# A change to a kernel

A Trainium2 kernel in raw Bass. Each change is traced through the code before it is run; then its result is given, and at the end why.

## The inputs

The reference program's inputs, by name, type and shape:

~~~text
r_dense_features: float32 [2048, 128]
ids: int32 [2048, 26]
tbl_0: float32 [1250, 128]
tbl_1: float32 [12500, 128]
tbl_2: float32 [1250, 128]
tbl_3: float32 [1250, 128]
tbl_4: float32 [125000, 128]
tbl_5: float32 [1250, 128]
tbl_6: float32 [1000, 128]
tbl_7: float32 [1000, 128]
tbl_8: float32 [1250, 128]
tbl_9: float32 [1000, 128]
tbl_10: float32 [12500, 128]
tbl_11: float32 [12500, 128]
tbl_12: float32 [1000, 128]
tbl_13: float32 [1250, 128]
tbl_14: float32 [1000, 128]
tbl_15: float32 [1000, 128]
tbl_16: float32 [1250, 128]
tbl_17: float32 [1000, 128]
tbl_18: float32 [1000, 128]
tbl_19: float32 [1250, 128]
tbl_20: float32 [1000, 128]
tbl_21: float32 [1000, 128]
tbl_22: float32 [12500, 128]
tbl_23: float32 [1250, 128]
tbl_24: float32 [12500, 128]
tbl_25: float32 [12500, 128]
W_top1: float32 [479, 512]
b_top1: float32 [512]
W_top2: float32 [512, 256]
b_top2: float32 [256]
W_top3: float32 [256, 1]
~~~

## The kernel

This version passes the check below. Parts that the changes do not touch are left out, as marked.

~~~python
import concourse.bass as bass
from concourse import mybir
from contextlib import ExitStack
BATCH = 2048
DIM = 128
TABLE_ROWS = [1250, 12500, 1250, 1250, 125000, 1250, 1000, 1000, 1250, 1000, 12500, 12500, 1000,
              1250, 1000, 1000, 1250, 1000, 1000, 1250, 1000, 1000, 12500, 1250, 12500, 12500]
N_TABLES = len(TABLE_ROWS)
FEATURES = N_TABLES + 1
HIDDEN1 = 512
HIDDEN2 = 256
TILE = 128
N_TILES = BATCH // TILE
SLOTS = 2
# ... lines 15 to 21 stand in the diff
N_GATHERED = len(GATHERED_TABLES)
TABLE_ORDER = GATHERED_TABLES + ONEHOT_TABLES
SPLIT = N_GATHERED + 1
OH_ROWS = 8
OH_PARTS = SMALL // OH_ROWS
OH_HALVES = 1
HALF_ROWS = OH_ROWS // OH_HALVES
HALVES = N_ONEHOT * OH_HALVES
ONEHOT_BUFS = 3
EARLY_TABLES = 3
LOAD_PARTS = 112
# ... lines 33 to 48 stand in the diff
          (3, 1, 0), (15, 1, 69), (18, 1, 102),
          (6, 2, 0), (9, 2, 60), (21, 2, 111)]
KT_BLOCKS = [[m for m in BLOCKS if m[1] == kt] for kt in range(PAIR_KT)]
BLOCKS.sort()
KT_ROWS = [127, 126, 126, 128]
BIAS_ROW = 126
KT1 = PAIR_KT + 1
# ... lines 56 to 61 stand in the diff
    place = [0] + [t + 1 for t in TABLE_ORDER]
    i, j = sorted((place[f], place[g + 1]))
    return i * (2 * FEATURES - i - 1) // 2 + j - i - 1
def batch_slot(n):
    slot = n % EMB_SLOTS
    return slot, sum(BATCH_SIZES[k % T_BATCHES] for k in range(slot, n + 1, EMB_SLOTS))
def bank_uses(bank, n):
# ... lines 69 to 75 stand in the diff
    ALU = mybir.AluOpType
    ACT = mybir.ActivationFunctionType
    ids_v = ids.rearrange("(p t) f -> p (t f)", t=N_TILES)
    out_v = out.rearrange("(p t) o -> p (t o)", t=N_TILES)
    ctx = ExitStack()
    with ctx:
        def sb(name, shape, dt=fp32):
            return ctx.enter_context(nc.sbuf_tensor(name, shape, dt))
        def pb(name, shape):
            return ctx.enter_context(nc.psum_tensor(name, shape, fp32))
        def sem(name):
            return ctx.enter_context(nc.semaphore(name))
        def over(name, shape):
            with nc.sbuf_tensor(name + "_raw", shape, fp32) as raw:
                pass
            return raw, sb(name + "_low", shape, fp32r)
        def under(name, shape):
            return ctx2.enter_context(nc.sbuf_tensor(name, shape, fp32))
        ids_all = sb("ids_all", [128, N_TILES, N_GATHERED], i32)
        with nc.sbuf_tensor("ids_by_table", [128, GCOLS], i32) as ids_by_table:
# ... lines 96 to 107 stand in the diff
        row_id = sb("row_id", [128, OH_ROWS])
        x1 = sb("x1", [128, KT1, GCOLS])
        x1_high = sb("x1_high", [128, KT1, GCOLS], fp32r)
        x1_low = sb("x1_low", [128, KT1, GCOLS], fp32r)
        h1_high = sb("h1_high", [128, M1, GCOLS], fp32r)
        h1_low = sb("h1_low", [128, M1, GCOLS], fp32r)
        h2 = sb("h2", [128, M2, GCOLS])
        y = sb("y", [128, N_TILES])
        w1_high = sb("w1_high", [128, KT1, HIDDEN1], fp32r)
        w1_raw, w1_low = over("w1", [128, KT1, HIDDEN1])
        w2_high = sb("w2_high", [128, M1, HIDDEN2], fp32r)
        w2_raw, w2_low = over("w2", [128, M1, HIDDEN2])
        w3_sb = sb("w3_sb", [128, M2])
        b2_sb = sb("b2_sb", [128, M2])
        ident = sb("ident", [128, 128])
        ident_r = sb("ident_r", [128, 128], fp32r)
        onehot = sb("onehot", [128, ONEHOT_BUFS, HALF_ROWS, GCOLS], fp32r)
        ps_t = [pb(f"ps_t{i}", [128, PER_BANK * TILE]) for i in range(2)]
        ps_g = [pb(f"ps_g{i}", [128, CHUNK, 128]) for i in range(2)]
# ... lines 127 to 130 left out
        gathered = [sem(f"gathered{i}") for i in range(EMB_SLOTS)]
        dense_loaded = sem("dense_loaded")
        dense_copied = sem("dense_copied")
# ... lines 134 to 139 left out
        setup_done = sem("setup_done")
        ids_casted = sem("ids_casted")
        table_loaded = [sem(f"table_loaded{i}") for i in range(N_ONEHOT)]
# ... lines 143 to 146 left out
        weights_high_made = sem("weights_high_made")
        weights_low_made = sem("weights_low_made")
        ids_spread = sem("ids_spread")
        onehot_made = sem("onehot_made")
        onehot_used = sem("onehot_used")
        products_copied = sem("products_copied")
        transposed = sem("transposed")
# ... lines 154 to 161 stand in the diff
        h1_high_made = sem("h1_high_made")
        h1_low_made = sem("h1_low_made")
        h2_made = sem("h2_made")
        h2_copied = sem("h2_copied")
        y_made = sem("y_made")
        y_copied = sem("y_copied")
        last_weights_loaded = sem("last_weights_loaded")
        last_x1_packed = [sem(f"last_x1_packed{kt}") for kt in range(PAIR_KT)]
        last_h1_made = sem("last_h1_made")
        last_h1_even = sem("last_h1_even")
        last_h1_odd = sem("last_h1_odd")
        last_h2_made = sem("last_h2_made")
# ... lines 174 to 198 stand in the diff
        last_h2_banks = [ps_g[1][:, m * CHUNK // 2, :] for m in range(M2)]
        last_y = ps_g[0][:, 0, 0:SLOTS]
        table_banks = [ps_g[1][0:OH_PARTS, h * CHUNK // 2:(h + 1) * CHUNK // 2, :].rearrange("p k n -> p (k n)")
                       for h in range(2)]
        table_halves = [slice(h * PER_BANK * TILE, (h + 1) * PER_BANK * TILE) for h in range(2)]
        weights = [(w1.rearrange("(k p) n -> p k n", p=128), w1_raw, w1_high, w1_low),
                   (w2.rearrange("(k p) n -> p k n", p=128), w2_raw, w2_high, w2_low)]
        WEIGHT_PARTS = [(0, k, k + 1) for k in range(KT1)] + [(1, k, k + 2) for k in range(0, M1, 2)]
        def weight_bank(n):
            w, first, last = WEIGHT_PARTS[n]
            return ps_m[n % 2][:, :].rearrange("p (k n) -> p k n", k=last - first)
        block = ctx.enter_context(nc.Block())
        @block.sync
        def _(sp):
            sp.dma_start(ids_all[:, :, :].rearrange("p t f -> p (t f)"), ids_v).then_inc(ids_loaded, 16)
            for i in range(N_ONEHOT):
                src = tables[ONEHOT_TABLES[i]].rearrange("(p k) d -> p (k d)", k=OH_ROWS)
                for p in (slice(0, LOAD_PARTS), slice(LOAD_PARTS, OH_PARTS)):
# ... lines 217 to 253 stand in the diff
        @block.gpsimd
        def _(pool):
            pool.memset(ident[:, :], 0.0).then_inc(ident_ready, 1)
            pool.wait_ge(ident_ready, 1)
            pool.affine_select(out=ident[:, :], in_=ident[:, :], compare_op=ALU.not_equal, fill=1.0,
                               base=0, pattern=[[-1, 128]], channel_multiplier=1).then_inc(ident_ready, 1)
            pool.iota(row_id_int[:, :], pattern=[[1, OH_ROWS]], base=0, channel_multiplier=OH_ROWS)\
                .then_inc(row_ids_made, 1)
            pool.wait_ge(ids_loaded, 16)
            for t in range(N_TILES):
                for i in range(T_BATCHES):
                    n = t * T_BATCHES + i
                    slot, _ = batch_slot(n)
                    if n >= EMB_SLOTS:
                        pool.wait_ge(transposed, n - EMB_SLOTS + 1)
                    for k in range(BATCH_SIZES[i]):
                        f = i * PER_BANK + k
                        pool.indirect_dma_start(
# ... lines 272 to 285 stand in the diff
                row = i * GROUPS + q
                nc.tensor.matmul(ps_m[i % 2][:, 0:GCOLS], ident_r[:, row:row + 1].to_broadcast([128, 128]),
                                 ids_cast[:, :], start=True, stop=True).then_inc(ids_spread, 1)
            def onehot_product(q, i):
                if q == 0:
                    pe.wait_ge(table_high_made, i + 1)
# ... lines 292 to 301 stand in the diff
                    for k in range(HALF_ROWS):
                        r = h * HALF_ROWS + k
                        for part in (table_high, table_low):
                            last = nc.tensor.matmul(
                                onehot_rows(q, i, 1), part[:, i, r * DIM:(r + 1) * DIM],
                                onehot[0:OH_PARTS, half % ONEHOT_BUFS, k, :],
                                start=(r == 0 and part is table_high),
                                stop=(r == OH_ROWS - 1 and part is table_low))
                    last.then_inc(onehot_used, 1)
                if i + 3 < N_ONEHOT:
                    pe.wait_ge(onehot_made, q * HALVES + (i + 2) * OH_HALVES)
                    spread_ids(q, i + 3)
            def transpose_batch(q, b, i):
                n = (SLOTS * q + b) * T_BATCHES + i
                slot, count = batch_slot(n)
                pe.wait_ge(gathered[slot], 16 * count)
                if n >= 2:
                    pe.wait_ge(bank_copied[n % 2], bank_uses(n % 2, n))
                for k in range(BATCH_SIZES[i]):
                    last = nc.tensor.transpose(ps_t[n % 2][:, k * TILE:(k + 1) * TILE], emb[:, slot, k, :], ident[:, :])
                last.then_inc(transposed, 1)
            def products_and_transposes(q):
                for i in range(N_ONEHOT):
                    onehot_product(q, i)
                    for k in batches_after(i):
                        transpose_batch(q, 0, k)
            def features_ready(q, b):
                for bank in range(2):
# ... lines 330 to 355 stand in the diff
                    pe.wait_ge(weights_high_made, len(WEIGHT_PARTS))
                    pe.wait_ge(weights_low_made, len(WEIGHT_PARTS))
            def layer1(u, m):
                if m == 1 and u > 0:
                    pe.wait_ge(y_copied, u)
                if m >= 2:
                    pe.wait_ge(h1_low_made, M1 * u + m - 1)
                for kt in range(KT1):
                    n = KT_ROWS[kt]
                    w = slice(m * 128, (m + 1) * 128)
                    last = split_products(h_bank(m), w1_high[0:n, kt, w], w1_low[0:n, kt, w],
                                          x1_high[0:n, kt, :], x1_low[0:n, kt, :], kt == 0, kt == KT1 - 1)
                last.then_inc(h1_made, 1)
            def layer2(u):
                def products(m, kts):
                    w = slice(m * 128, (m + 1) * 128)
                    for kt in kts:
                        last = split_products(h_bank(m), w2_high[:, kt, w], w2_low[:, kt, w],
                                              h1_high[:, kt, :], h1_low[:, kt, :], kt == 0, kt == M1 - 1)
                    return last
# ... lines 376 to 381 left out
            def layer3(u):
# ... lines 383 to 385 left out
                for b in range(SLOTS):
                    for kt in range(M2):
                        last = nc.tensor.matmul(ps_y[:, b:b + 1], h2[:, kt, tile_cols(b)], w3_sb[:, kt:kt + 1],
                                                start=(kt == 0), stop=(kt == M2 - 1))
                last.then_inc(y_made, 1)
            def last_layer1(b, kts):
                for kt in kts:
                    if kt < PAIR_KT and b == 1:
                        pe.wait_ge(last_x1_packed[kt], 16 * len(KT_BLOCKS[kt]))
                    n = KT_ROWS[kt]
                    for m in range(M1):
                        last = nc.tensor.matmul(last_h1_banks[m], w1_last[0:n, kt, m * 128:(m + 1) * 128],
                                                x1[0:n, kt, tile_cols(b)], start=(kt == PAIR_KT), stop=(kt == PAIR_KT - 1))
                        if kt == PAIR_KT - 1:
                            last.then_inc(last_h1_made, 1)
            def last_layer2(b):
                for kt in range(M1):
                    if b == 0:
                        pe.wait_ge(last_h1_odd, kt + 1)
                    elif kt % 2 == 0:
# ... lines 406 to 408 left out
                    for m in range(M2):
                        last = nc.tensor.matmul(last_h2_banks[m], w2_last[:, kt, m * 128:(m + 1) * 128],
                                                h1_last[:, kt, tile_cols(b)], start=(kt == 0), stop=(kt == M1 - 1))
                        if kt == M1 - 1:
                            last.then_inc(last_h2_made, 1)
            def last_layer3(b):
                pe.wait_ge(last_h2_even, b + 1)
                pe.wait_ge(last_h2_odd, b + 1)
                for kt in range(M2):
                    last = nc.tensor.matmul(last_y[:, b:b + 1], h2[:, kt, tile_cols(b)], w3_sb[:, kt:kt + 1],
                                            start=(kt == 0), stop=(kt == M2 - 1))
                return last
            def first_tile(q):
                products_and_transposes(q)
                if q > 1:
                    layer3(q - 2)
                transpose_batch(q, 1, 0)
                features_ready(q, 0)
                for c in range(CHUNKS):
# ... lines 428 to 434 stand in the diff
            pe.wait_ge(onehot_made, OH_HALVES)
            spread_ids(0, 2)
            for q in range(LAST):
                first_tile(q)
                if q > 0:
                    x1_ready(q - 1)
                for m in range(M1):
                    if q > 0:
                        layer1(q - 1, m)
                    if 2 + m < T_BATCHES:
# ... lines 445 to 448 left out
                for c in range(CHUNKS):
                    gram_chunk(q, 1, c)
# ... lines 451 to 457 left out
                    if c == 2:
                        pe.wait_ge(onehot_made, (q + 1) * HALVES + OH_HALVES)
                        spread_ids(q + 1, 2)
            first_tile(LAST)
            x1_ready(LAST - 1)
            for m in range(M1):
                layer1(LAST - 1, m)
                if m == 1:
                    transpose_batch(LAST, 1, 2)
            layer2(LAST - 1)
            transpose_batch(LAST, 1, 3)
# ... lines 469 to 475 stand in the diff
            last_layer1(0, [PAIR_KT] + list(range(PAIR_KT)))
            pe.wait_ge(last_h1_odd, M1)
# ... lines 478 to 486 stand in the diff
            last_layer1(1, range(PAIR_KT))
            last_layer2(1)
            last_layer3(1).then_inc(y_made, 1)
        @block.vector
        def _(dve):
            def make_half(q, i, h):
                half = q * HALVES + i * OH_HALVES + h
                dve.wait_ge(ids_spread, N_ONEHOT * q + i + 1)
                if half >= ONEHOT_BUFS:
                    dve.wait_ge(onehot_used, half - ONEHOT_BUFS + 1)
                shape = [128, HALF_ROWS, GCOLS]
                rows = row_id[:, h * HALF_ROWS:(h + 1) * HALF_ROWS]
                nc.vector.tensor_tensor(
                    onehot[:, half % ONEHOT_BUFS, :, :], ps_m[i % 2][:, 0:GCOLS].unsqueeze(1).to_broadcast(shape),
                    rows.unsqueeze(2).to_broadcast(shape), ALU.is_equal).then_inc(onehot_made, 1)
            def make_halves(q, first, last):
                for n in range(first, last):
# ... lines 504 to 522 stand in the diff
                nc.vector.tensor_sub(x1_low[:, PAIR_KT, :], x1[:, PAIR_KT, :],
                                     x1_high[:, PAIR_KT, :].bitcast(fp32)).then_inc(dense_low, 1)
            def split_h1(u, m):
                dve.wait_ge(h1_high_made, M1 * u + m + 1)
                nc.vector.scalar_tensor_tensor(
                    h1_low[:, m, :], h_bank(m), 0.0, h1_high[:, m, :].bitcast(fp32),
                    op0=ALU.max, op1=ALU.subtract).then_inc(h1_low_made, 1)
            def split_weights(n):
                w, first, last = WEIGHT_PARTS[n]
                dve.wait_ge(weights_high_made, n + 1)
                _, _, high, low = weights[w]
                k = slice(first, last)
                nc.vector.tensor_sub(low[:, k, :], weight_bank(n), high[:, k, :].bitcast(fp32))\
# ... lines 536 to 542 stand in the diff
            dve.wait_ge(ids_by_table_loaded, 16)
            nc.vector.tensor_copy(ids_cast[:, :], ids_by_table[:, :]).then_inc(ids_casted, 1)
            dve.wait_ge(row_ids_cast, 1)
            make_halves(0, 0, OH_HALVES)
            for i in range(N_ONEHOT):
                for h, part in enumerate(table_halves):
                    dve.wait_ge(table_in_bank[h], i + 1)
                    nc.vector.tensor_sub(table_low[:, i, part], table_banks[h],
                                         table_high[:, i, part].bitcast(fp32)).then_inc(table_low_made, 1)
                if i + 1 < N_ONEHOT:
                    make_halves(0, (i + 1) * OH_HALVES, (i + 2) * OH_HALVES)
# ... lines 554 to 565 stand in the diff
                if q == 0:
                    split_weights(0)
                for m in range(M1):
                    if q > 0:
                        split_h1(q - 1, m)
                    if 2 + m < T_BATCHES:
                        copy_transposes(q, 2 + m)
                    if q == 0:
                        split_weights(m + 1)
# ... lines 575 to 587 stand in the diff
                    copy_transposes(LAST, 2)
            def last_relu1(b, m):
                dve.wait_ge(last_h1_made, b * M1 + m + 1)
                nc.vector.tensor_scalar(h1_last[:, m, tile_cols(b)], last_h1_banks[m], 0.0, None, op0=ALU.max)\
                    .then_inc(last_h1_odd, 1)
            copy_transposes(LAST, 3)
            for m in range(M1):
# ... lines 595 to 601 stand in the diff
                    for m in range(1, M1, 2):
                        last_relu1(b, m)
                dve.wait_ge(last_h2_made, b * M2 + 2)
                nc.vector.tensor_scalar(h2[:, 1, tile_cols(b)], last_h2_banks[1], b2_sb[:, 1:2], 0.0,
                                        op0=ALU.add, op1=ALU.max).then_inc(last_h2_odd, 1)
        @block.scalar
        def _(act):
            act.dma_start(ids_by_table[:, :], ids_t).then_inc(ids_by_table_loaded, 16)
            act.dma_start(x1[:, PAIR_KT, :], dense_t[:, 0:GCOLS]).then_inc(dense_loaded, 16)
            with nc.allow_non_contiguous_dma(reason="512 values, once"):
                act.dma_start(b2_sb[:, :], b2.rearrange("(m p) -> p m", p=128)).then_inc(vectors_loaded, 16)
                act.dma_start(w3_sb[:, :], w3.rearrange("(m p) o -> p (m o)", p=128)).then_inc(vectors_loaded, 16)
            def split_table(i):
                act.wait_ge(table_loaded[i], 32)
                nc.scalar.activation(table_high[:, i, :], table_raw[:, i, :], ACT.Copy)\
                    .then_inc(table_high_made, 1)
                for h, part in enumerate(table_halves):
                    if i > 0:
                        act.wait_ge(table_low_made, 2 * (i - 1) + h + 1)
                    nc.scalar.activation(table_banks[h], table_raw[:, i, part], ACT.Copy)\
                        .then_inc(table_in_bank[h], 1)
# ... lines 623 to 660 stand in the diff
            def relu1(u):
                for m in range(M1):
                    act.wait_ge(h1_made, M1 * u + m + 1)
                    nc.scalar.activation(h1_high[:, m, :], h_bank(m), ACT.Relu).then_inc(h1_high_made, 1)
            def relu2(u):
                for m in range(M2):
                    act.wait_ge(h2_made, M2 * u + m + 1)
                    nc.scalar.activation(h2[:, m, :], h_bank(m), ACT.Relu, bias=b2_sb[:, m:m + 1])\
                        .then_inc(h2_copied, 1)
            def copy_scores(u):
                act.wait_ge(y_made, u + 1)
                nc.scalar.activation(y[:, SLOTS * u:SLOTS * (u + 1)], ps_y, ACT.Copy).then_inc(y_copied, 1)
            def split_weights(n):
                w, first, last = WEIGHT_PARTS[n]
                act.wait_ge(weights_loaded[w], 16)
                _, raw, high, _ = weights[w]
                k = slice(first, last)
                if n < 2:
                    act.wait_ge(onehot_made, HALVES)
                else:
                    act.wait_ge(weights_low_made, n - 1)
                nc.scalar.activation(weight_bank(n), raw[:, k, :], ACT.Copy)
                nc.scalar.activation(high[:, k, :], raw[:, k, :], ACT.Copy)\
                    .then_inc(weights_high_made, 1)
# ... lines 685 to 696 stand in the diff
                if q == 0:
                    for n in range(len(WEIGHT_PARTS)):
                        split_weights(n)
                else:
                    relu1(q - 1)
                split_dense()
                if q == 1:
                    act.wait_ge(vectors_loaded, 32)
                if q > 0:
                    relu2(q - 1)
                for c in range(CHUNKS):
                    copy_gram(q, 1, c)
# ... lines 709 to 723 stand in the diff
                    nc.scalar.activation(h1_last[:, m, tile_cols(b)], last_h1_banks[m], ACT.Relu)\
                        .then_inc(last_h1_even, 1)
                act.wait_ge(last_h2_made, b * M2 + 1)
                nc.scalar.activation(h2[:, 0, tile_cols(b)], last_h2_banks[0], ACT.Relu, bias=b2_sb[:, 0:1])\
                    .then_inc(last_h2_even, 1)
            act.wait_ge(y_made, GROUPS)
            nc.scalar.activation(y[:, SLOTS * LAST:], last_y, ACT.Copy).then_inc(y_copied, 1)
def w1_rows(a, b1, np):
    rows = np.zeros((KT1, 128, HIDDEN1), a.dtype)
    for f0, kt, row in BLOCKS:
        n, g = block_size(f0)
        for f in range(f0, f0 + n):
            for k in range(f, PAIR_G):
                rows[kt, row + (f - f0) * g + k - f0] = a[pair_row(f, k)]
    rows[0, BIAS_ROW] = b1
    rows[PAIR_KT] = a[FEATURES * (FEATURES - 1) // 2:]
    return rows.reshape(KT1 * 128, HIDDEN1)
def kernel(**inputs):
    import numpy as _np
    import concourse.bacc as _bacc
    from concourse import mybir as _mybir
    from concourse.bass_utils import run_bass_kernel_spmd as _run
# ... lines 746 to 752 stand in the diff
    arrays, args = {}, {}
    for name in names:
        a = inputs[name]
        if name == "ids":
            a = a[:, GATHERED_TABLES]
        if name == "W_top1":
            a = w1_rows(_np.asarray(a), _np.asarray(inputs["b_top1"]), _np)
        a = _np.ascontiguousarray(a)
# ... lines 761 to 767 stand in the diff
~~~

## The check

Each version is built for the chip and then run in the instruction-level simulator with its race detector on. The run must end, and the outputs must be finite and agree with the reference within bounds. A version can fail by a data race, a semaphore race, a deadlock, NaN or inf, wrong values, a read of memory that it has not written, or a refusal by the build. The simulator fills memory that was never written with NaN and refuses most reads of bytes that still belong to an earlier tile.

## Change 1, to the kernel above

~~~diff
--- before.py
+++ after.py
@@ -15,7 +15,7 @@
 GROUPS = N_TILES // SLOTS
 GCOLS = SLOTS * TILE
 LAST = GROUPS - 1
-N_ONEHOT = 8
+N_ONEHOT = 9
 SMALL = min(TABLE_ROWS)
 ONEHOT_TABLES = [f for f in range(N_TABLES) if TABLE_ROWS[f] == SMALL][:N_ONEHOT]
 GATHERED_TABLES = [f for f in range(N_TABLES) if f not in ONEHOT_TABLES]
@@ -33,16 +33,17 @@
 PER_BANK = 512 // TILE
 BATCH_SIZES = [min(PER_BANK, N_GATHERED - i) for i in range(0, N_GATHERED, PER_BANK)]
 T_BATCHES = len(BATCH_SIZES)
-EMB_SLOTS = 6
-ROWS = 32
-PACK = 128 // ROWS
+EMB_SLOTS = 8
+PACK = 4
 GMM = TILE // PACK
 CHUNK = 8
 CHUNKS = GMM // CHUNK
 PAIR_G = FEATURES - 1
+GRAM_M = PACK * PAIR_G
+ROWS = 32
+LAST_M = (PACK - 1) * ROWS + PAIR_G
 PER_GRAM = CHUNK * 128 // GCOLS
-GRAM_M = (PACK - 1) * ROWS + PAIR_G
-DVE_CLASS = PACK - 1
+COPIES = -(-N_ONEHOT // 2)
 BLOCK = 3
 PAIR_KT = 3
 BLOCKS = [(0, 0, 0), (12, 0, 78), (24, 0, 120),
@@ -56,6 +57,8 @@
 M1 = HIDDEN1 // 128
 M2 = HIDDEN2 // 128
 N_MOVES = len(BLOCKS)
+STORES = [(0, 12), (12, PAIR_G - 12)]
+N_STORES = PACK * len(STORES)
 def block_size(f):
     return min(BLOCK, PAIR_G - f), PAIR_G - f
 def pair_row(f, g):
@@ -69,7 +72,7 @@
     return len(range(bank, n, 2))
 def batches_after(i):
     return [k for k in range(T_BATCHES) if max(0, N_ONEHOT - 1 - T_BATCHES + k) == i]
-def build(nc, dense_t, ids, ids_t, tables, w1, w2, b2, w3, out):
+def build(nc, dense_t, ids, ids_t, tables, w1, w2, b2, w3, scratch, out):
     fp32 = mybir.dt.float32
     fp32r = mybir.dt.float32r
     i32 = mybir.dt.int32
@@ -96,12 +99,15 @@
             pass
         ids_cast = sb("ids_cast", [128, GCOLS], fp32r)
         emb = sb("emb", [128, EMB_SLOTS, PER_BANK, DIM])
-        featT = sb("featT", [128, SLOTS, TILE, ROWS])
-        gram = sb("gram", [PAIR_G, PAIR_G, GCOLS])
+        featT = sb("featT", [128, SLOTS * GMM, FEATURES, PACK])
+        gram_all = sb("gram", [GRAM_M, PACK * PAIR_G * GMM])
+        gram = gram_all[:, :].rearrange("p (j g k) -> p j g k", j=PACK, g=PAIR_G)
+        last_gram = gram_all[0:PAIR_G, :].rearrange("f (g s) -> f g s", g=PAIR_G)
         with ExitStack() as ctx2:
             w1_last = under("w1_last", [128, KT1, HIDDEN1])
             w2_last = under("w2_last", [128, M1, HIDDEN2])
             h1_last = under("h1_last", [128, M1, GCOLS])
+            feat_last = under("feat_last", [128, TILE, ROWS])
         table_high = sb("table_high", [OH_PARTS, N_ONEHOT, OH_ROWS * DIM], fp32r)
         table_raw, table_low = over("table", [OH_PARTS, N_ONEHOT, OH_ROWS * DIM])
         row_id_int = sb("row_id_int", [128, OH_ROWS], i32)
@@ -154,8 +160,10 @@
         bank_copied = [sem(f"bank_copied{i}") for i in range(2)]
         gram_made = sem("gram_made")
         gram_copied = sem("gram_copied")
-        gram_copied_too = sem("gram_copied_too")
-        x1_packed = [sem(f"x1_packed{b}") for b in range(SLOTS)]
+        last_gram_copied = sem("last_gram_copied")
+        last_features_made = sem("last_features_made")
+        gram_stored = [sem(f"gram_stored{b}") for b in range(SLOTS)]
+        x1_packed = sem("x1_packed")
         x1_high_made = sem("x1_high_made")
         x1_low_made = sem("x1_low_made")
         h1_made = sem("h1_made")
@@ -174,25 +182,35 @@
         last_h2_even = sem("last_h2_even")
         last_h2_odd = sem("last_h2_odd")
         out_stored = sem("out_stored")
-        def features(f, n):
-            return featT[:, :, :, f:f + n].rearrange("d b s f -> d f b s")
+        def features(f, n, b=None):
+            packs = slice(0, SLOTS * GMM) if b is None else slice(b * GMM, (b + 1) * GMM)
+            return featT[:, packs, f:f + n, :].rearrange("d m f j -> d f m j")
+        def last_features(f, n):
+            return feat_last[:, :, f:f + n].rearrange("d s f -> d f s")
         def onehot_rows(q, i, n):
             at = i % PER_GRAM * GCOLS
-            buffer = ps_g[0 if q == 0 else i // PER_GRAM]
+            buffer = ps_g[0 if q == 0 else i // PER_GRAM % 2]
             return buffer[:, :, :].rearrange("p k n -> p (k n)")[:, at:at + n * GCOLS]
-        def transposed_batch(b, i, n):
+        def transposed_batch(q, b, i):
+            n = (SLOTS * q + b) * T_BATCHES + i
             k = BATCH_SIZES[i]
-            src = ps_t[n % 2][:, 0:k * TILE].rearrange("d (f s) -> d f s", f=k)
-            return src, features(1 + i * PER_BANK, k)[:, :, b, :]
+            src = ps_t[n % 2][:, 0:k * TILE]
+            if (q, b) == (LAST, 1):
+                return last_features(1 + i * PER_BANK, k), src.rearrange("d (f s) -> d f s", f=k)
+            return features(1 + i * PER_BANK, k, b), src.rearrange("d (f m j) -> d f m j", f=k, j=PACK)
         def tile_cols(b):
             return slice(b * TILE, (b + 1) * TILE)
-        def gram_copy(q, b, c, s):
-            cols = gram[:, :, b * TILE + c * CHUNK * PACK:b * TILE + (c + 1) * CHUNK * PACK]
-            cols = cols.rearrange("f g (k s) -> f s k g", s=PACK)
-            src = ps_g[(b * CHUNKS + c) % 2][s * ROWS:s * ROWS + PAIR_G, :, s * PAIR_G:(s + 1) * PAIR_G]
-            return cols[:, s, :, :], src
-        def dve_classes(q, b):
-            return (2, 3) if (q, b) == (LAST, 1) else (DVE_CLASS,)
+        def gram_copy(b, c):
+            n = b * CHUNKS + c
+            src = ps_g[n % 2][0:GRAM_M, :, 0:GRAM_M].rearrange("p k (g j) -> p j g k", j=PACK)
+            return gram[:, :, :, c * CHUNK:(c + 1) * CHUNK], src
+        def last_gram_copy(c, s):
+            at = s * GMM + c * CHUNK
+            src = ps_g[c % 2][s * ROWS:s * ROWS + PAIR_G, :, s * PAIR_G:(s + 1) * PAIR_G]
+            return last_gram[:, :, at:at + CHUNK], src.rearrange("f k g -> f g k")
+        def last_block(f, kt, row):
+            n, g = block_size(f)
+            return x1[row:row + n * g, kt, tile_cols(1)], last_gram[f:f + n, f:PAIR_G, :]
         def h_bank(m):
             return ps_m[m % 2][:, 0:GCOLS]
         last_h1_banks = [ps[:, 0:TILE] for ps in ps_m + ps_t]
@@ -217,37 +235,44 @@
                     sp.dma_start(table_raw[p, i, :], src[p, :]).then_inc(table_loaded[i], 16)
             for n, (src, raw, _, _) in enumerate(weights):
                 sp.dma_start(raw[:, :, :], src).then_inc(weights_loaded[n], 16)
-            def pack_x1(q, b):
+            def store_gram(q, b):
+                sp.wait_ge(gram_copied, CHUNKS * (SLOTS * q + b + 1))
+                if q > 1:
+                    sp.wait_ge(x1_packed, 16 * N_MOVES * (q - 1))
+                for j in range(PACK):
+                    for f, n in STORES:
+                        sp.dma_start(scratch[q % 2, f:f + n, f:PAIR_G, b * TILE + j * GMM:b * TILE + (j + 1) * GMM],
+                                     gram[f * PACK + j:(f + n - 1) * PACK + j + 1:PACK, j, f:PAIR_G, :])\
+                            .then_inc(gram_stored[b], 16)
+            def pack_x1(q, tiles):
                 if q > 0:
-                    sp.wait_ge(x1_high_made, SLOTS * (q - 1) + b + 1)
-                    sp.wait_ge(x1_low_made, SLOTS * (q - 1) + b + 1)
-                sp.wait_ge(gram_copied, CHUNKS * (SLOTS * q + b + 1))
-                sp.wait_ge(gram_copied_too, CHUNKS * (SLOTS * q + b + 1))
+                    sp.wait_ge(x1_high_made, q)
+                    sp.wait_ge(x1_low_made, q)
+                for b in range(tiles):
+                    sp.wait_ge(gram_stored[b], 16 * N_STORES * (q + 1))
                 for f, kt, row in BLOCKS:
                     n, g = block_size(f)
-                    sp.dma_start(x1[row:row + n * g, kt, tile_cols(b)], gram[f:f + n, f:PAIR_G, tile_cols(b)])\
-                        .then_inc(x1_packed[b], 16)
+                    cols = slice(0, tiles * TILE)
+                    sp.dma_start(x1[row:row + n * g, kt, cols], scratch[q % 2, f:f + n, f:PAIR_G, cols])\
+                        .then_inc(x1_packed, 16)
             def load_dense(q):
                 sp.wait_ge(dense_copied, q)
                 sp.wait_ge(dense_high, q)
                 sp.wait_ge(dense_low, q)
                 sp.dma_start(x1[:, PAIR_KT, :], dense_t[:, q * GCOLS:(q + 1) * GCOLS]).then_inc(dense_loaded, 16)
             for q in range(LAST):
-                pack_x1(q, 0)
+                store_gram(q, 0)
                 load_dense(q + 1)
-                pack_x1(q, 1)
+                store_gram(q, 1)
+                pack_x1(q, SLOTS)
             sp.wait_ge(onehot_used, HALVES * GROUPS)
             sp.dma_start(w1_last[:, :, :], weights[0][0]).then_inc(last_weights_loaded, 16)
             sp.dma_start(w2_last[:, :, :], weights[1][0]).then_inc(last_weights_loaded, 16)
-            pack_x1(LAST, 0)
-            sp.wait_ge(x1_high_made, SLOTS * LAST)
-            sp.wait_ge(x1_low_made, SLOTS * LAST)
-            sp.wait_ge(gram_copied, SLOTS * CHUNKS * GROUPS)
-            sp.wait_ge(gram_copied_too, SLOTS * CHUNKS * GROUPS)
-            for f, kt, row in KT_BLOCKS[0]:
-                n, g = block_size(f)
-                sp.dma_start(x1[row:row + n * g, kt, tile_cols(1)], gram[f:f + n, f:PAIR_G, tile_cols(1)])\
-                    .then_inc(last_x1_packed[kt], 16)
+            store_gram(LAST, 0)
+            pack_x1(LAST, 1)
+            sp.wait_ge(last_gram_copied, 2 * CHUNKS)
+            for move in KT_BLOCKS[0]:
+                sp.dma_start(*last_block(*move)).then_inc(last_x1_packed[0], 16)
             sp.wait_ge(y_copied, GROUPS)
             sp.dma_start(out_v, y[:, :]).then_inc(out_stored, 16)
             sp.wait_ge(out_stored, 16)
@@ -272,14 +297,11 @@
                             out=emb[:, slot, k, :], out_offset=None, in_=tables[GATHERED_TABLES[f]][:, :],
                             in_offset=bass.IndirectOffsetOnAxis(ap=ids_all[:, t, f:f + 1], axis=0),
                         ).then_inc(gathered[slot], 16)
-            pool.wait_ge(x1_high_made, SLOTS * LAST)
-            pool.wait_ge(x1_low_made, SLOTS * LAST)
-            pool.wait_ge(gram_copied, SLOTS * CHUNKS * GROUPS)
-            pool.wait_ge(gram_copied_too, SLOTS * CHUNKS * GROUPS)
-            for f, kt, row in KT_BLOCKS[2]:
-                n, g = block_size(f)
-                pool.dma_start(x1[row:row + n * g, kt, tile_cols(1)], gram[f:f + n, f:PAIR_G, tile_cols(1)])\
-                    .then_inc(last_x1_packed[kt], 16)
+            pool.wait_ge(x1_high_made, LAST)
+            pool.wait_ge(x1_low_made, LAST)
+            pool.wait_ge(last_gram_copied, 2 * CHUNKS)
+            for move in KT_BLOCKS[2]:
+                pool.dma_start(*last_block(*move)).then_inc(last_x1_packed[2], 16)
         @block.tensor
         def _(pe):
             def spread_ids(q, i):
@@ -292,10 +314,10 @@
                     pe.wait_ge(table_low_made, 2 * (i + 1))
                     if i >= PER_GRAM:
                         pe.wait_ge(products_copied, (i - PER_GRAM) // 2 + 1)
-                elif i in (0, N_ONEHOT // 2):
-                    chunks = CHUNKS * SLOTS * q - (1 if i == 0 else 0)
-                    pe.wait_ge(gram_copied, chunks)
-                    pe.wait_ge(gram_copied_too, chunks)
+                elif i in (0, PER_GRAM):
+                    pe.wait_ge(gram_copied, CHUNKS * SLOTS * q - (1 if i == 0 else 0))
+                elif i == 2 * PER_GRAM:
+                    pe.wait_ge(products_copied, COPIES * q + 1)
                 for h in range(OH_HALVES):
                     half = q * HALVES + i * OH_HALVES + h
                     pe.wait_ge(onehot_made, half + 1)
@@ -330,26 +352,37 @@
                     pe.wait_ge(bank_copied[bank], bank_uses(bank, (SLOTS * q + b + 1) * T_BATCHES))
                 if b == 0:
                     pe.wait_ge(dense_copied, q + 1)
-                    pe.wait_ge(products_copied, N_ONEHOT // 2 * (q + 1))
+                    pe.wait_ge(products_copied, COPIES * (q + 1))
+                elif q == LAST:
+                    pe.wait_ge(last_features_made, 3)
             def gram_chunk(q, b, c):
                 n = b * CHUNKS + c
                 if n >= 2:
                     pe.wait_ge(gram_copied, SLOTS * CHUNKS * q + n - 1)
-                    pe.wait_ge(gram_copied_too, SLOTS * CHUNKS * q + n - 1)
+                for k in range(CHUNK):
+                    m = b * GMM + c * CHUNK + k
+                    last = nc.tensor.matmul(ps_g[n % 2][0:GRAM_M, k, 0:GRAM_M],
+                                            featT[:, m, 0:PAIR_G, :].rearrange("d f j -> d (f j)"),
+                                            featT[:, m, 1:FEATURES, :], start=True, stop=True)
+                last.then_inc(gram_made, 1)
+            def last_gram_chunk(c):
+                if c >= 2:
+                    pe.wait_ge(last_gram_copied, 2 * (c - 1))
+                else:
+                    pe.wait_ge(gram_copied, SLOTS * CHUNKS * LAST + CHUNKS + c - 1)
                 for k in range(CHUNK):
                     s = (c * CHUNK + k) * PACK
-                    last = nc.tensor.matmul(
-                        ps_g[n % 2][0:GRAM_M, k, 0:PACK * PAIR_G],
-                        featT[:, b, s:s + PACK, :].rearrange("d s f -> d (s f)")[:, 0:GRAM_M],
-                        featT[:, b, s:s + PACK, 1:FEATURES], start=True, stop=True)
+                    rows = feat_last[:, s:s + PACK, :].rearrange("d s f -> d (s f)")[:, 0:LAST_M]
+                    last = nc.tensor.matmul(ps_g[c % 2][0:LAST_M, k, 0:GRAM_M], rows,
+                                            feat_last[:, s:s + PACK, 1:FEATURES], start=True, stop=True)
                 last.then_inc(gram_made, 1)
             def split_products(out, w_high, w_low, x_high, x_low, first, final):
                 nc.tensor.matmul(out, w_high, x_high, start=first, stop=False)
                 nc.tensor.matmul(out, w_high, x_low, start=False, stop=False)
                 return nc.tensor.matmul(out, w_low, x_high, start=False, stop=final)
             def x1_ready(u):
-                pe.wait_ge(x1_high_made, SLOTS * (u + 1))
-                pe.wait_ge(x1_low_made, SLOTS * (u + 1))
+                pe.wait_ge(x1_high_made, u + 1)
+                pe.wait_ge(x1_low_made, u + 1)
                 pe.wait_ge(dense_high, u + 1)
                 pe.wait_ge(dense_low, u + 1)
                 if u == 0:
@@ -428,7 +461,7 @@
                     gram_chunk(q, 0, c)
                 transpose_batch(q, 1, 1)
             pe.wait_ge(ids_casted, 1)
-            pe.wait_ge(setup_done, 3)
+            pe.wait_ge(setup_done, 2)
             for i in range(2):
                 spread_ids(0, i)
             pe.wait_ge(row_ids_cast, 1)
@@ -469,7 +502,7 @@
             layer3(LAST - 1)
             pe.wait_ge(last_weights_loaded, 32)
             pe.wait_ge(dense_loaded, 16 * GROUPS)
-            pe.wait_ge(x1_packed[0], 16 * N_MOVES * GROUPS)
+            pe.wait_ge(x1_packed, 16 * N_MOVES * GROUPS)
             pe.wait_ge(y_copied, LAST)
             for bank in range(2):
                 pe.wait_ge(bank_copied[bank], bank_uses(bank, N_TILES * T_BATCHES - 1))
@@ -478,9 +511,8 @@
             transpose_batch(LAST, 1, 4)
             features_ready(LAST, 1)
             for c in range(CHUNKS):
-                gram_chunk(LAST, 1, c)
-            pe.wait_ge(gram_copied, SLOTS * CHUNKS * GROUPS)
-            pe.wait_ge(gram_copied_too, SLOTS * CHUNKS * GROUPS)
+                last_gram_chunk(c)
+            pe.wait_ge(last_gram_copied, 2 * CHUNKS)
             last_layer2(0)
             last_layer1(1, [PAIR_KT])
             last_layer3(0)
@@ -504,19 +536,18 @@
                     make_half(q, n // OH_HALVES, n % OH_HALVES)
             def copy_transposes(q, i):
                 n = (SLOTS * q + 1) * T_BATCHES + i
-                src, dst = transposed_batch(1, i, n)
                 dve.wait_ge(transposed, n + 1)
-                nc.vector.tensor_copy(dst, src).then_inc(bank_copied[n % 2], 1)
-            def copy_gram(q, b, c):
-                dve.wait_ge(gram_made, CHUNKS * (SLOTS * q + b) + c + 1)
-                if q > 0 and c == 0:
-                    dve.wait_ge(x1_packed[b], 16 * N_MOVES * q)
-                for s in dve_classes(q, b):
-                    last = nc.vector.tensor_copy(*gram_copy(q, b, c, s))
-                last.then_inc(gram_copied_too, 1)
-            def split_x1(q, b):
-                dve.wait_ge(x1_high_made, SLOTS * q + b + 1)
-                at = slice(0, 128), slice(0, PAIR_KT), tile_cols(b)
+                nc.vector.tensor_copy(*transposed_batch(q, 1, i)).then_inc(bank_copied[n % 2], 1)
+            def copy_last_gram(c):
+                dve.wait_ge(gram_made, SLOTS * CHUNKS * LAST + CHUNKS + c + 1)
+                if c == 0:
+                    dve.wait_ge(gram_stored[0], 16 * N_STORES * GROUPS)
+                for s in range(PACK // 2, PACK):
+                    last = nc.vector.tensor_copy(*last_gram_copy(c, s))
+                last.then_inc(last_gram_copied, 1)
+            def split_x1(q):
+                dve.wait_ge(x1_high_made, q + 1)
+                at = slice(0, 128), slice(0, PAIR_KT)
                 nc.vector.tensor_sub(x1_low[at], x1[at], x1_high[at].bitcast(fp32)).then_inc(x1_low_made, 1)
             def split_dense(q):
                 dve.wait_ge(dense_high, q + 1)
@@ -536,7 +567,6 @@
                     .then_inc(weights_low_made, 1)
             dve.wait_ge(row_ids_made, 1)
             nc.vector.tensor_copy(row_id[:, :], row_id_int[:, :]).then_inc(row_ids_cast, 1)
-            nc.vector.memset(featT[:, :, :, FEATURES:ROWS], 0.0).then_inc(setup_done, 1)
             nc.vector.memset(x1[96:128, 0:PAIR_KT, :], 1.0).then_inc(setup_done, 1)
             dve.wait_ge(ident_ready, 2)
             nc.vector.tensor_copy(ident_r[:, :], ident[:, :]).then_inc(setup_done, 1)
@@ -554,12 +584,12 @@
             for q in range(GROUPS):
                 if q > 0:
                     make_halves(q, ONEHOT_BUFS, HALVES)
-                    split_x1(q - 1, 0)
+                if q == LAST:
+                    dve.wait_ge(onehot_used, HALVES * GROUPS)
+                    nc.vector.memset(feat_last[:, :, FEATURES:ROWS], 0.0).then_inc(last_features_made, 1)
                 copy_transposes(q, 0)
-                for c in range(CHUNKS):
-                    if q > 0 and c == 2:
-                        split_x1(q - 1, 1)
-                    copy_gram(q, 0, c)
+                if q > 0:
+                    split_x1(q - 1)
                 copy_transposes(q, 1)
                 if q == LAST:
                     continue
@@ -575,13 +605,7 @@
                 if q == 0:
                     split_weights(M1 + 1)
                 split_dense(q)
-                copy_gram(q, 1, 0)
-                make_halves(q + 1, 0, 1)
-                copy_gram(q, 1, 1)
-                copy_gram(q, 1, 2)
-                make_halves(q + 1, 1, 2)
-                copy_gram(q, 1, 3)
-                make_halves(q + 1, 2, ONEHOT_BUFS)
+                make_halves(q + 1, 0, ONEHOT_BUFS)
             for m in range(M1):
                 split_h1(LAST - 1, m)
                 if m == 1:
@@ -595,7 +619,7 @@
                 last_relu1(0, m)
             copy_transposes(LAST, 4)
             for c in range(CHUNKS):
-                copy_gram(LAST, 1, c)
+                copy_last_gram(c)
             dve.wait_ge(vectors_loaded, 32)
             for b in range(SLOTS):
                 if b == 1:
@@ -623,38 +647,44 @@
             for i in range(EARLY_TABLES):
                 split_table(i)
             def copy_products(q, j):
-                act.wait_ge(onehot_used, HALVES * q + 2 * OH_HALVES * (j + 1))
+                n = min(2, N_ONEHOT - 2 * j)
+                act.wait_ge(onehot_used, HALVES * q + OH_HALVES * (2 * j + n))
                 nc.scalar.activation(
-                    features(SPLIT + 2 * j, 2),
-                    onehot_rows(q, 2 * j, 2).rearrange("d (f b s) -> d f b s", f=2, b=SLOTS),
+                    features(SPLIT + 2 * j, n),
+                    onehot_rows(q, 2 * j, n).rearrange("d (f m j) -> d f m j", f=n, j=PACK),
                     ACT.Copy).then_inc(products_copied, 1)
             def copy_transposes(q, i):
                 n = SLOTS * q * T_BATCHES + i
-                src, dst = transposed_batch(0, i, n)
                 act.wait_ge(transposed, n + 1)
-                nc.scalar.activation(dst, src, ACT.Copy).then_inc(bank_copied[n % 2], 1)
+                nc.scalar.activation(*transposed_batch(q, 0, i), ACT.Copy).then_inc(bank_copied[n % 2], 1)
             def copy_first_half(q):
                 act.wait_ge(dense_loaded, 16 * (q + 1))
-                nc.scalar.activation(featT[:, :, :, 0], x1[:, PAIR_KT, :].rearrange("d (b s) -> d b s", b=SLOTS),
+                nc.scalar.activation(featT[:, :, 0, :].rearrange("d (b k) j -> d b k j", b=SLOTS),
+                                     x1[:, PAIR_KT, :].rearrange("d (b j k) -> d b k j", b=SLOTS, j=PACK),
                                      ACT.Copy).then_inc(dense_copied, 1)
                 for i in range(N_ONEHOT):
                     if q == 0 and EARLY_TABLES + i < N_ONEHOT:
                         split_table(EARLY_TABLES + i)
-                    if i % 2 == 1:
+                    if i % 2 == 1 or i == N_ONEHOT - 1:
                         copy_products(q, i // 2)
                     for k in batches_after(i):
                         copy_transposes(q, k)
             def copy_gram(q, b, c):
                 act.wait_ge(gram_made, CHUNKS * (SLOTS * q + b) + c + 1)
-                if q > 0 and c == 0:
-                    act.wait_ge(x1_packed[b], 16 * N_MOVES * q)
-                for s in [s for s in range(PACK) if s not in dve_classes(q, b)]:
-                    dst, src = gram_copy(q, b, c, s)
-                    last = nc.scalar.activation(dst, src, ACT.Copy)
-                last.then_inc(gram_copied, 1)
-            def split_x1(q, b):
-                act.wait_ge(x1_packed[b], 16 * N_MOVES * (q + 1))
-                at = slice(0, 128), slice(0, PAIR_KT), tile_cols(b)
+                if c == 0 and (q, b) != (0, 0):
+                    act.wait_ge(gram_stored[1 - b], 16 * N_STORES * (q + b))
+                dst, src = gram_copy(b, c)
+                nc.scalar.activation(dst, src, ACT.Copy).then_inc(gram_copied, 1)
+            def copy_last_gram(c):
+                act.wait_ge(gram_made, SLOTS * CHUNKS * LAST + CHUNKS + c + 1)
+                if c == 0:
+                    act.wait_ge(gram_stored[0], 16 * N_STORES * GROUPS)
+                for s in range(PACK // 2):
+                    last = nc.scalar.activation(*last_gram_copy(c, s), ACT.Copy)
+                last.then_inc(last_gram_copied, 1)
+            def split_x1(q):
+                act.wait_ge(x1_packed, 16 * N_MOVES * (q + 1))
+                at = slice(0, 128), slice(0, PAIR_KT)
                 nc.scalar.activation(x1_high[at], x1[at], ACT.Copy).then_inc(x1_high_made, 1)
             def split_dense():
                 nc.scalar.activation(x1_high[:, PAIR_KT, :], x1[:, PAIR_KT, :], ACT.Copy).then_inc(dense_high, 1)
@@ -685,12 +715,10 @@
             for q in range(GROUPS):
                 copy_first_half(q)
                 if q > 0:
-                    split_x1(q - 1, 0)
+                    split_x1(q - 1)
                 if q > 1:
                     copy_scores(q - 2)
                 for c in range(CHUNKS):
-                    if q > 0 and c == 2:
-                        split_x1(q - 1, 1)
                     copy_gram(q, 0, c)
                 if q == LAST:
                     continue
@@ -709,15 +737,18 @@
             relu1(LAST - 1)
             relu2(LAST - 1)
             copy_scores(LAST - 1)
+            act.wait_ge(onehot_used, HALVES * GROUPS)
+            act.wait_ge(dense_copied, GROUPS)
+            act.wait_ge(products_copied, COPIES * GROUPS)
+            for f, n in ((0, 1), (SPLIT, N_ONEHOT)):
+                nc.scalar.activation(last_features(f, n).rearrange("d f (m j) -> d f m j", j=PACK), features(f, n, 1),
+                                     ACT.Copy).then_inc(last_features_made, 1)
             for c in range(CHUNKS):
-                copy_gram(LAST, 1, c)
-            act.wait_ge(x1_low_made, SLOTS * LAST)
-            act.wait_ge(gram_copied, SLOTS * CHUNKS * GROUPS)
-            act.wait_ge(gram_copied_too, SLOTS * CHUNKS * GROUPS)
-            for f, kt, row in KT_BLOCKS[1]:
-                n, g = block_size(f)
-                act.dma_start(x1[row:row + n * g, kt, tile_cols(1)], gram[f:f + n, f:PAIR_G, tile_cols(1)])\
-                    .then_inc(last_x1_packed[kt], 16)
+                copy_last_gram(c)
+            act.wait_ge(x1_low_made, LAST)
+            act.wait_ge(last_gram_copied, 2 * CHUNKS)
+            for move in KT_BLOCKS[1]:
+                act.dma_start(*last_block(*move)).then_inc(last_x1_packed[1], 16)
             for b in range(SLOTS):
                 for m in range(0, M1, 2) if b == 1 else []:
                     act.wait_ge(last_h1_made, b * M1 + m + 1)
@@ -746,7 +777,9 @@
     nc = _bacc.Bacc("TRN2", target_bir_lowering=False, num_devices=1)
     by_tile = _np.asarray(inputs["r_dense_features"]).reshape(TILE, N_TILES, DIM).transpose(2, 1, 0)
     inputs["dense_t"] = by_tile.reshape(DIM, BATCH)
-    by_table = _np.asarray(inputs["ids"]).reshape(TILE, GROUPS, SLOTS, N_TABLES).transpose(3, 1, 2, 0)
+    in_packs = _np.arange(TILE).reshape(PACK, GMM).T.reshape(TILE)
+    inputs["ids"] = _np.asarray(inputs["ids"]).reshape(TILE, N_TILES, N_TABLES)[in_packs].reshape(BATCH, N_TABLES)
+    by_table = inputs["ids"].reshape(TILE, GROUPS, SLOTS, N_TABLES).transpose(3, 1, 2, 0)
     inputs["ids_t"] = by_table[(ONEHOT_TABLES + GATHERED_TABLES)[:128 // GROUPS]].reshape(128, GCOLS)
     names = ["dense_t", "ids", "ids_t"] + [f"tbl_{f}" for f in range(N_TABLES)]
     names += ["W_top1", "W_top2", "b_top2", "W_top3"]
@@ -761,7 +794,8 @@
         arrays[f"in_{name}_dram"] = a
         args[name] = nc.dram_tensor(f"in_{name}_dram", a.shape, _mybir.dt.from_np(a.dtype), kind="ExternalInput").ap()
     out = nc.dram_tensor("out_0_dram", (BATCH, 1), _mybir.dt.float32, kind="ExternalOutput").ap()
+    scratch = nc.dram_tensor("gram_dram", (2, PAIR_G, PAIR_G, GCOLS), _mybir.dt.float32, kind="Internal").ap()
     build(nc, args["dense_t"], args["ids"], args["ids_t"], [args[f"tbl_{f}"] for f in range(N_TABLES)],
-          args["W_top1"], args["W_top2"], args["b_top2"], args["W_top3"], out)
+          args["W_top1"], args["W_top2"], args["b_top2"], args["W_top3"], scratch, out)
     r = _run(nc, [arrays], core_ids=[0])
     return r.results[0]["out_0_dram"]
~~~

### Trace

1. Hunks in order.
- Constants: N_ONEHOT 8→9, EMB_SLOTS 6→8, GRAM_M 104, LAST_M 122, COPIES 5, STORES.
- Buffers: featT becomes [128,64,27,4], gram becomes [104,3328] with the view `last_gram`, feat_last is new under table_high, and a DRAM `scratch` is added.
- Semaphores: gram_copied_too goes; last_gram_copied, last_features_made and gram_stored[2] arrive; x1_packed becomes one semaphore.
- Helpers: views with samples in (m j) order.
- SP: store_gram to scratch, pack_x1 from scratch. Pool: waits changed.
- PE: product waits, gram matmuls, last_gram_chunk.
- DVE: copy_gram removed, copy_last_gram and the feat_last memset added.
- ACT: copies all normal grams and the odd ninth product, and shares the last gram.
- Host: ids permuted by in_packs.

2. Counts. Ten tables have 1000 rows, so nine exist. N_GATHERED = 17, batches 4,4,4,4,1, T_BATCHES 5, SPLIT 18, and 18+9 = 27 features. ids_cast rows reach 8*8+7 = 71 of 128.

3. Space, as changes in bytes per partition: emb +4096, featT 32768→27648 (−5120), gram 26624→13312 (−13312), two table areas +4096 each, ids_all −64. The net is −6208, so it shrinks. The `under` tiles take 8192+4096+4096+16384 = 32768, inside table_high's 36864.

4. Sample order. in_packs[4m+j] = 32j+m, and emb partitions, ids_t columns and `(f m j)` agree. Dense goes through "d (b j k) -> d b k j", the same mapping. store_gram writes columns j*32+k, natural order again. For the last tile, `at = s*GMM + c*CHUNK` also gives 32s+m. Values agree.

5. Does pack_x1 read scratch that was not written? Rows 0..11 store g 0:26 and rows 12..25 store g 12:26; block 9 reads g 9:26 and block 12 reads g 12:26. All is covered. Reuse of scratch[q%2] waits `x1_packed, 16*N_MOVES*(q-1)`. Could pack q-1's increments meet it? pack_x1(q-1) is issued only after x1_high_made q-1, whose ACT instruction waited for pack q-2 in full. Ordered.

6. gram is one buffer per tile. copy_gram(q,1,0) waits gram_stored[0] ≥ 128(q+1), and copy_gram(q,0,0) waits gram_stored[1] ≥ 128q. store_gram waits gram_copied 4(2q+b+1). ACT alone increments gram_copied, so its prefix counts are exact.

7. Products in ps_g. For q=0, i=8 goes to columns 0:256 of ps_g[0] after products_copied ≥ 3, that is products 4 and 5. For q>0 it waits 5q+1, that is products 0 and 1, the only ones in that bank. Copy j=4 has n=1 and waits onehot_used 9q+9. gram_chunk starts after products_copied 5(q+1). No overlap.

8. Startup. Table 8 splits at ACT's i=5 and waits for table 7's low half; DVE makes half 7 first, which needs onehot_used 5 and the spread after product 4. Product 4 needs products_copied 1, done at i=1. No cycle. The transposes move to i = 3..7 on both PE and ACT.

9. Removed DVE copy_gram carried waits on gram_made. DVE now writes featT tile 1 after `transposed`; is that after the old gram reads? PE's product i=4 waits gram_copied 8q before that transpose is issued, so the old matmuls are done. setup_done falls to 2 with two increments left, and featT has no padding to clear.

10. feat_last. Both DVE and ACT wait onehot_used 72 before writing. Features 0 and 18..26 come from ACT, 1..17 from DVE, 27..31 from the memset. last_features_made ≥ 3 is the total of its increments (one DVE, two ACT), so it is unambiguous. The ACT copy waits dense_copied 8 and products_copied 40 for its own writes.

11. Now the last gram. PE: `if c >= 2: pe.wait_ge(last_gram_copied, 2 * (c - 1))`, else gram_copied 59+c. ACT increments last_gram_copied once per chunk for s = 0,1, and DVE once per chunk for s = 2,3. Is the value 2 at c=2 necessarily ACT chunk 0 plus DVE chunk 0? PE issues chunks 0 and 1 with no wait on that semaphore, raising gram_made to 61 and 62. ACT needs only 61 for chunk 0 and 62 for chunk 1. So ACT can reach 2 alone while DVE has not finished chunk 0.

12. Does anything tie ACT chunk 1 to DVE chunk 0? Both wait gram_stored[0] once, at c == 0, and then only gram_made. PE's features_ready(LAST,1) forces DVE's copy_transposes(LAST,4), but nothing about DVE's gram copies. The engines run independently by the Trainium skill's overview page. So the wait at 2 can be met by {ACT0, ACT1}, {ACT0, DVE0} or {DVE0, DVE1}. PE chunk 2 then writes ps_g[0] over chunk 0's partitions 64..121, which DVE may still be reading. The old code had two semaphores, one per engine.

13. At c=3 the value is 4: ACT 0,1,2 plus DVE 0 also reach it, leaving DVE chunk 1 in ps_g[1] unprotected. The later waits at 2*CHUNKS = 8 are totals and exact.

14. Operands elsewhere: copy_gram is [104,4,26,8] on both sides, PSUM to SBUF on ACT; store_gram steps partitions by 4 in dim 0 only; matmul outputs are 104 columns inside one bank. The last moves wait for x1_high and x1_low at 7, so tile 1 of x1 is free. No failure found.

15. Weighing. The build, the earlier groups and the values look sound. The one fault is last_gram_copied, incremented by two unordered engines and waited on at the partial counts 2 and 4. The ambiguity exists on every schedule; the PSUM overwrite it allows depends on timing. The forecast is a semaphore race at the third last-gram chunk, with a data race on ps_g as the alternative name.

Verdict before the run: it fails with a semaphore race (chance of passing: 5 in 100).

### Result

The version failed with a semaphore race.

~~~text
SemaphoreRace: DVE (I-4838) increments semaphore 146:last_gram_copied from 2 to 3 and is not ordered after PE (I-4318)'s wait for it >= 2, which can be met by Activation (I-5374) (incremented it to 1) and also by this update: on hardware the wait may pass after either.
~~~

## Trying a fix

Steps 11 to 13 found this: PE I-4318 is the c = 2 wait for 2, Activation I-5374 supplies 1, and DVE I-4838 makes 3. A repair can count each engine's copies separately, also at c = 3, keeping the new layout and the split of the copies.

~~~diff
--- before.py
+++ after.py
@@ -162,4 +162,5 @@
         gram_copied = sem("gram_copied")
         last_gram_copied = sem("last_gram_copied")
+        last_gram_copied_too = sem("last_gram_copied_too")
         last_features_made = sem("last_features_made")
         gram_stored = [sem(f"gram_stored{b}") for b in range(SLOTS)]
@@ -271,5 +272,6 @@
             store_gram(LAST, 0)
             pack_x1(LAST, 1)
-            sp.wait_ge(last_gram_copied, 2 * CHUNKS)
+            sp.wait_ge(last_gram_copied, CHUNKS)
+            sp.wait_ge(last_gram_copied_too, CHUNKS)
             for move in KT_BLOCKS[0]:
                 sp.dma_start(*last_block(*move)).then_inc(last_x1_packed[0], 16)
@@ -300,5 +302,6 @@
             pool.wait_ge(x1_high_made, LAST)
             pool.wait_ge(x1_low_made, LAST)
-            pool.wait_ge(last_gram_copied, 2 * CHUNKS)
+            pool.wait_ge(last_gram_copied, CHUNKS)
+            pool.wait_ge(last_gram_copied_too, CHUNKS)
             for move in KT_BLOCKS[2]:
                 pool.dma_start(*last_block(*move)).then_inc(last_x1_packed[2], 16)
@@ -368,5 +371,6 @@
             def last_gram_chunk(c):
                 if c >= 2:
-                    pe.wait_ge(last_gram_copied, 2 * (c - 1))
+                    pe.wait_ge(last_gram_copied, c - 1)
+                    pe.wait_ge(last_gram_copied_too, c - 1)
                 else:
                     pe.wait_ge(gram_copied, SLOTS * CHUNKS * LAST + CHUNKS + c - 1)
@@ -513,5 +517,6 @@
             for c in range(CHUNKS):
                 last_gram_chunk(c)
-            pe.wait_ge(last_gram_copied, 2 * CHUNKS)
+            pe.wait_ge(last_gram_copied, CHUNKS)
+            pe.wait_ge(last_gram_copied_too, CHUNKS)
             last_layer2(0)
             last_layer1(1, [PAIR_KT])
@@ -545,5 +550,5 @@
                 for s in range(PACK // 2, PACK):
                     last = nc.vector.tensor_copy(*last_gram_copy(c, s))
-                last.then_inc(last_gram_copied, 1)
+                last.then_inc(last_gram_copied_too, 1)
             def split_x1(q):
                 dve.wait_ge(x1_high_made, q + 1)
@@ -747,5 +752,6 @@
                 copy_last_gram(c)
             act.wait_ge(x1_low_made, LAST)
-            act.wait_ge(last_gram_copied, 2 * CHUNKS)
+            act.wait_ge(last_gram_copied, CHUNKS)
+            act.wait_ge(last_gram_copied_too, CHUNKS)
             for move in KT_BLOCKS[1]:
                 act.dma_start(*last_block(*move)).then_inc(last_x1_packed[1], 16)
~~~

Each semaphore now has one incrementing engine, so a count of c - 1 names the copies of chunks 0 to c - 2, and the final waits ask each for 4. The new risks are one more semaphore and a missed waiter; all five waiters are patched. A second fault in the last group could still show, since the first run stopped there, but the scratch, product and feat_last counts recount cleanly. A pass is likely. Chance of passing: 86 in 100.

The patched version passed the check.

The run confirms that separate counts for ACT and DVE remove the reported race and that the printed waiters of the old counter still end; the patched version was not run on a chip. The patch cures the fault and takes back no part of the change: PE asks for the copies of chunks 0 to `c - 2`, as intended. No printed place still waits on a partial last-gram count shared by these two engines.

## Why change 1 failed

The rule behind the message: a wait for a count must not be meetable by an update that it did not count. Where every increment is 1, as on `last_gram_copied`, an increment beyond the counted ones is safe only if ordered after the wait or after those counted. Before the change `gram_copied` and `gram_copied_too` kept one engine to a count.

A chip is exposed: after ACT 0 and ACT 1, PE may overwrite `ps_g[0]` while DVE reads its partitions from 64 up. The Trainium skill's PSUM page says a TensorE write and a VectorE read on one bank and quadrant at once raise `PSUM_COLLISION` and spoil data. Not run.

The trace in hindsight. The forecast was right. Steps 11 and 12 decided it, and both hold. Recounted: `gram_made` 61 and 62, PE's first waits 59 and 60, three sets that reach 2, 8 as the exact total, a net space change of −6208 bytes per partition.

Step 13's second place, the wait at 4 for chunk 3, is the same fault; the patched version has it no longer, since it waits 2 on each semaphore. Its passing run, which leaves the rest of the change as it was, meets the doubts on scratch reuse, `feat_last`, sample order and operands without a complaint from the check.

To carry over. When a change folds two engines' completion counters into one semaphore, check every wait below the total: if either engine can run a step ahead, its extra increment can stand in for the other's. Where every increment is 1 and nothing orders one engine's increments against the other's, a partial count does not say whose steps are done, while the wait for the full total remains exact.
